# Second layer of the feature MLP turned to hidden-by-batch layout, with an fp32 fold and a separate last-bank path

A Trainium2 kernel in raw Bass, reviewed for correctness before it was run.

## The reference

~~~python
import numpy as np
import jax
import jax.numpy as jnp
def _softmax(x, axis=-1):
    return jax.nn.softmax(x, axis=axis)
def _gelu(x):
    return jax.nn.gelu(x, approximate=True)
def _silu(x):
    return jax.nn.silu(x)
def _sigmoid(x):
    return jax.nn.sigmoid(x)
def _layernorm(x, axis=-1, eps=1e-05):
    m = jnp.mean(x, axis=axis, keepdims=True)
    v = jnp.var(x, axis=axis, keepdims=True)
    return (x - m) / jnp.sqrt(v + eps)
def _scatter_add(tgt, idx, src, axis=0):
    return tgt.at[idx].add(src)
def _segment_sum(src, seg, n):
    return jax.ops.segment_sum(src, seg, n)
kernel_name = 'mk_rec_standalone_d1_rec_r8_39ea29'
def setup_inputs(seed: int=0):
    np.random.seed(seed)
    _w = jnp.asarray
    def _rec_inputs():
        import jax
        import jax.numpy as jnp
        _rk = jax.random.key(seed)
        r_features = jax.random.uniform(jax.random.fold_in(_rk, 1), (512, 2, 5128), jnp.float32, 0.0, 1)
        r_stm = 0.00782532 + 1.00527 * jax.random.normal(jax.random.fold_in(_rk, 2), (512, 2, 1), jnp.float32)
        return (r_features, r_stm)
    r_features, r_stm = _rec_inputs()
    def _L0_rec_setup():
        import jax, jax.numpy as jnp
        import numpy as np
        B, P, NUM_FEATURES, M = (512, 2, 5128, 512)
        key = jax.random.key(seed)
        ks = jax.random.split(key, 8)
        return {'features': jax.random.uniform(ks[0], (B, P, NUM_FEATURES), dtype=jnp.float32), 'stm': jax.random.normal(ks[1], (B, P, 1), dtype=jnp.float32), 'W_ft': jax.random.normal(ks[2], (M, NUM_FEATURES), dtype=jnp.float32) * 0.01, 'b_ft': jax.random.normal(ks[3], (M,), dtype=jnp.float32) * 0.01, 'W1': jax.random.normal(ks[4], (32, 2 * M), dtype=jnp.float32) * 0.05, 'b1': jax.random.normal(ks[5], (32,), dtype=jnp.float32) * 0.05, 'W2': jax.random.normal(ks[6], (1, 32), dtype=jnp.float32) * 0.1, 'b2': jax.random.normal(ks[7], (1,), dtype=jnp.float32) * 0.1}
    _L0_rec_all = _L0_rec_setup()
    _L0_rec_in = {k: v for k, v in _L0_rec_all.items() if k in ('W_ft', 'b_ft', 'W1', 'b1', 'W2', 'b2')}
    del _L0_rec_all
    return {'r_features': r_features, 'r_stm': r_stm, 'L0_rec_W_ft': _L0_rec_in['W_ft'], 'L0_rec_b_ft': _L0_rec_in['b_ft'], 'L0_rec_W1': _L0_rec_in['W1'], 'L0_rec_b1': _L0_rec_in['b1'], 'L0_rec_W2': _L0_rec_in['W2'], 'L0_rec_b2': _L0_rec_in['b2']}
def reference(r_features, r_stm, L0_rec_W_ft, L0_rec_b_ft, L0_rec_W1, L0_rec_b1, L0_rec_W2, L0_rec_b2):
    import jax
    import jax.numpy as jnp
    def _L0_rec_ref(features, stm, W_ft, b_ft, W1, b1, W2, b2):
        import jax, jax.numpy as jnp
        import numpy as np
        B, P, NUM_FEATURES, M = (512, 2, 5128, 512)
        w = jnp.einsum('bpf,mf->bpm', features, W_ft) + b_ft
        accumulator = stm * w
        l1_x = jnp.clip(accumulator, 0.0, 1.0).reshape(features.shape[0], -1)
        l2_x = jnp.clip(l1_x @ W1.T + b1, 0.0, 1.0)
        return l2_x @ W2.T + b2
    y = _L0_rec_ref(r_features, r_stm, L0_rec_W_ft, L0_rec_b_ft, L0_rec_W1, L0_rec_b1, L0_rec_W2, L0_rec_b2)
    return y
_drawn_inputs = setup_inputs
def setup_inputs(seed=0):
    import zlib
    import numpy as np
    out = dict(_drawn_inputs(seed))
    spreads = {}
    factors = {'L0_rec_b_ft': 2.8}
    for name, (base, spread) in spreads.items():
        noise = np.random.default_rng([zlib.crc32(name.encode()), seed]).standard_normal(out[name].shape)
        drawn = base * np.exp(spread * noise) if base else spread * noise
        out[name] = jnp.asarray(drawn.astype(out[name].dtype))
    for name, factor in factors.items():
        out[name] = (out[name] * factor).astype(out[name].dtype)
    return out
~~~

## The kernel before

This version passed the check below.

~~~python
import concourse.bass as bass
from concourse import mybir
from contextlib import ExitStack
def feature_mlp_kernel(
    nc: bass.Bass,
    wx: bass.AP,
    b_ft: bass.AP,
    stm: bass.AP,
    w1: bass.AP,
    b1: bass.AP,
    w2b2: bass.AP,
    out: bass.AP,
):
    fp32 = mybir.dt.float32
    fp32r = mybir.dt.float32r
    bf16 = mybir.dt.bfloat16
    ALU = mybir.AluOpType
    ACT = mybir.ActivationFunctionType
    P = 128
    F, COLS = wx.shape
    M = b_ft.shape[0] * b_ft.shape[1]
    ROWS = stm.shape[1]
    BATCH = ROWS // 2
    N = 512
    MT = M // P
    HALVES = ROWS // N
    BANKS = MT * HALVES
    H2 = w1.shape[2]
    BT = BATCH // P
    TILES = F // P
    REST = F - TILES * P
    RING = 5
    GROUPS = TILES // RING
    CLOSING = 4
    REST_PARTS = 3
    QUAD = 32
    WARM_UPS = 7
    W0 = N
    X0 = (0, N + M)
    assert COLS == M + ROWS and TILES == GROUPS * RING and BATCH == N and REST <= QUAD
    assert CLOSING < RING
    ctx = ExitStack()
    with ctx:
        def sb(name, shape, dt=fp32):
            return ctx.enter_context(nc.sbuf_tensor(name, shape, dt))
        def sem(name):
            return ctx.enter_context(nc.semaphore(name))
        raw = sb("raw", [P, RING, COLS])
        high = sb("high", [P, RING, COLS], fp32r)
        low = sb("low", [P, RING, COLS], fp32r)
        rest_raw = sb("rest_raw", [REST_PARTS * QUAD, COLS])
        rest = sb("rest", [REST_PARTS * QUAD, COLS], fp32r)
        warm = sb("warm", [P, 1, P], bf16)
        b_ft_sb = sb("b_ft_sb", [P, MT])
        stm_sb = sb("stm_sb", [P, ROWS])
        w1_raw = sb("w1_raw", [P, BANKS, H2])
        w1_split = sb("w1_split", [P, BANKS, 2, H2], fp32r)
        b1_row = sb("b1_row", [1, 1, 2 * H2])
        ones = sb("ones", [1, P])
        w2b2_sb = sb("w2b2_sb", [P, 1, H2 + 1])
        scaled = sb("scaled", [P, BANKS, N])
        positive = sb("positive", [P, BANKS, N])
        l1_high = sb("l1_high", [P, BANKS, N], fp32r)
        l1_low = sb("l1_low", [P, BANKS, N], fp32r)
        l2_sum = sb("l2_sum", [P, BT, H2])
        l2 = sb("l2", [P, BT, H2 + 1])
        weighted = sb("weighted", [P, BT, H2 + 1])
        y = sb("y", [P, BT])
        acc = [ctx.enter_context(nc.psum_tensor(f"acc{b}", [P, N], fp32)) for b in range(BANKS)]
        l2_acc = acc[0][:, 0:BT * 2 * H2].rearrange("p (t n) -> p t n", t=BT)
        warm_ready = sem("warm_ready")
        raw_loaded = [sem(f"raw_loaded{s}") for s in range(RING)]
        first_loaded = [sem(f"first_loaded{n}") for n in range(3)]
        first_x_high = sem("first_x_high")
        first_w_high = sem("first_w_high")
        first_low = sem("first_low")
        rest_cleared = sem("rest_cleared")
        rest_loaded = sem("rest_loaded")
        rest_high_ready = sem("rest_high_ready")
        rest_ready = sem("rest_ready")
        high_ready = sem("high_ready")
        low_ready = sem("low_ready")
        tile_used = sem("tile_used")
        constants_loaded = sem("constants_loaded")
        constants_set = sem("constants_set")
        w1_high_ready = sem("w1_high_ready")
        w1_ready = sem("w1_ready")
        bank_done = sem("bank_done")
        scaled_ready = sem("scaled_ready")
        positive_ready = sem("positive_ready")
        l1_high_ready = sem("l1_high_ready")
        l1_ready = sem("l1_ready")
        l2_done = sem("l2_done")
        l2_sum_ready = sem("l2_sum_ready")
        l2_ready = sem("l2_ready")
        weighted_ready = sem("weighted_ready")
        y_ready = sem("y_ready")
        stored = sem("stored")
        CONSTANTS = 5
        CONSTANTS_SET = 3
        def tile_rows(tile):
            return wx[bass.ds(tile * P, P), :]
        block = ctx.enter_context(nc.Block())
        @block.sync
        def _(sp):
            for part, (a, b) in enumerate(((0, W0 + P), (W0 + P, X0[1]), (X0[1], COLS))):
                sp.dma_start(raw[:, 0, a:b], wx[0:P, a:b]).then_inc(first_loaded[part], 16)
            sp.wait_ge(rest_cleared, 1)
            for part in range(REST_PARTS):
                sp.dma_start(rest_raw[part * QUAD:part * QUAD + REST, :], wx[TILES * P:F, :])\
                  .then_inc(rest_loaded, 16)
            for slot in range(1, RING):
                sp.dma_start(raw[:, slot, :], tile_rows(slot)).then_inc(raw_loaded[slot], 16)
            sp.wait_ge(first_low, 3)
            sp.dma_start(raw[:, 0, :], tile_rows(RING)).then_inc(raw_loaded[0], 16)
            for slot in range(1, RING):
                sp.wait_ge(low_ready, slot)
                sp.dma_start(raw[:, slot, :], tile_rows(RING + slot)).then_inc(raw_loaded[slot], 16)
            with sp.Fori(2, GROUPS) as g:
                for slot in range(RING):
                    sp.wait_ge(low_ready, (g - 1) * RING + slot)
                    sp.dma_start(raw[:, slot, :], tile_rows(g * RING + slot)).then_inc(raw_loaded[slot], 16)
            sp.wait_ge(y_ready, 1)
            sp.dma_start(out.rearrange("(p t) o -> p (t o)", t=BT), y[:, :]).then_inc(stored, 16)
            sp.wait_ge(stored, 16)
        @block.gpsimd
        def _(pool):
            pool.memset(rest_raw[:, :], 0.0).then_inc(rest_cleared, 1)
            pool.memset(ones[:, :], 1.0).then_inc(constants_set, 1)
            pool.memset(b1_row[:, :, H2:2 * H2], 0.0).then_inc(constants_set, 1)
            pool.memset(l2[:, :, H2:H2 + 1], 1.0).then_inc(constants_set, 1)
            pool.wait_ge(low_ready, 2)
            pool.dma_start(b_ft_sb[:, :], b_ft).then_inc(constants_loaded, 16)
            pool.dma_start(stm_sb[:, :], stm.to_broadcast([P, ROWS])).then_inc(constants_loaded, 16)
            pool.dma_start(w1_raw[:, :, :], w1).then_inc(constants_loaded, 16)
            pool.dma_start(b1_row[:, 0, 0:H2], b1).then_inc(constants_loaded, 16)
            pool.dma_start(w2b2_sb[:, 0, :], w2b2.to_broadcast([P, H2 + 1])).then_inc(constants_loaded, 16)
        @block.scalar
        def _(act):
            def split_high(slot, a=0, b=COLS):
                return act.activation(high[:, slot, a:b], raw[:, slot, a:b], ACT.Copy)
            act.wait_ge(first_loaded[0], 16)
            split_high(0, X0[0], X0[0] + N).then_inc(first_x_high, 1)
            act.wait_ge(first_loaded[2], 16)
            split_high(0, X0[1], X0[1] + N).then_inc(first_x_high, 1)
            act.wait_ge(rest_loaded, 16 * REST_PARTS)
            act.activation(rest[:, :], rest_raw[:, :], ACT.Copy).then_inc(rest_high_ready, 1)
            for slot in range(1, RING):
                act.wait_ge(raw_loaded[slot], 16)
                split_high(slot).then_inc(high_ready, 1)
            act.wait_ge(raw_loaded[0], 16)
            act.wait_ge(tile_used, 1)
            split_high(0).then_inc(high_ready, 1)
            for slot in range(1, RING):
                act.wait_ge(raw_loaded[slot], 32)
                act.wait_ge(tile_used, slot + 1)
                split_high(slot).then_inc(high_ready, 1)
            with act.Fori(2, GROUPS) as g:
                for slot in range(RING):
                    act.wait_ge(raw_loaded[slot], g * 16 + (16 if slot else 0))
                    act.wait_ge(tile_used, (g - 1) * RING + slot + 1)
                    split_high(slot).then_inc(high_ready, 1)
            act.wait_ge(constants_loaded, 16 * CONSTANTS)
            act.activation(w1_split[:, :, 0, :], w1_raw[:, :, :], ACT.Copy).then_inc(w1_high_ready, 1)
            for bank in range(BANKS):
                act.wait_ge(scaled_ready, bank + 1)
                act.activation(positive[:, bank, :], scaled[:, bank, :], ACT.Relu).then_inc(positive_ready, 1)
        @block.vector
        def _(dve):
            def split_low(slot, a=0, b=COLS):
                return dve.tensor_tensor(low[:, slot, a:b], raw[:, slot, a:b],
                                         high[:, slot, a:b].bitcast(fp32), ALU.subtract)
            dve.memset(warm[:, :, :], 0.0).then_inc(warm_ready, 1)
            dve.wait_ge(first_loaded[0], 16)
            dve.tensor_copy(high[:, 0, W0:W0 + P], raw[:, 0, W0:W0 + P]).then_inc(first_w_high, 1)
            dve.wait_ge(first_loaded[1], 16)
            dve.tensor_copy(high[:, 0, W0 + P:W0 + M], raw[:, 0, W0 + P:W0 + M]).then_inc(first_w_high, 1)
            dve.wait_ge(first_x_high, 1)
            split_low(0, X0[0], X0[0] + N).then_inc(first_low, 1)
            dve.wait_ge(first_w_high, 2)
            split_low(0, W0, W0 + M).then_inc(first_low, 1)
            dve.wait_ge(first_x_high, 2)
            split_low(0, X0[1], X0[1] + N).then_inc(first_low, 1)
            dve.wait_ge(rest_high_ready, 1)
            for part, a, b in ((1, W0, W0 + M), (2, X0[0], X0[0] + N), (2, X0[1], X0[1] + N)):
                rows = slice(part * QUAD, (part + 1) * QUAD)
                dve.tensor_tensor(rest[rows, a:b], rest_raw[rows, a:b],
                                  rest[rows, a:b].bitcast(fp32), ALU.subtract).then_inc(rest_ready, 1)
            for tile in range(1, RING):
                dve.wait_ge(high_ready, tile)
                split_low(tile).then_inc(low_ready, 1)
            with dve.Fori(1, GROUPS) as g:
                for slot in range(RING):
                    dve.wait_ge(high_ready, g * RING + slot)
                    split_low(slot).then_inc(low_ready, 1)
            dve.wait_ge(constants_loaded, 16 * CONSTANTS)
            dve.wait_ge(w1_high_ready, 1)
            dve.tensor_tensor(w1_split[:, :, 1, :], w1_raw[:, :, :], w1_split[:, :, 0, :].bitcast(fp32),
                              ALU.subtract).then_inc(w1_ready, 1)
            for bank in range(BANKS):
                half, m = divmod(bank, MT)
                dve.wait_ge(bank_done, bank + 1)
                dve.scalar_tensor_tensor(scaled[:, bank, :], acc[bank][:, :], b_ft_sb[:, m:m + 1],
                                         stm_sb[:, half * N:(half + 1) * N], ALU.add, ALU.mult)\
                   .then_inc(scaled_ready, 1)
                dve.wait_ge(scaled_ready, bank + 1)
                dve.tensor_scalar(l1_high[:, bank, :], scaled[:, bank, :], 0.0, 1.0, ALU.max, ALU.min)\
                   .then_inc(l1_high_ready, 1)
                dve.wait_ge(positive_ready, bank + 1)
                dve.wait_ge(l1_high_ready, bank + 1)
                dve.scalar_tensor_tensor(l1_low[:, bank, :], positive[:, bank, :], 1.0,
                                         l1_high[:, bank, :].bitcast(fp32), ALU.min, ALU.subtract)\
                   .then_inc(l1_ready, 1)
            dve.wait_ge(l2_done, 1)
            dve.reduce_sum(l2_sum[:, :, :], l2_acc.rearrange("p t (s n) -> p t n s", s=2),
                           axis=mybir.AxisListType.X).then_inc(l2_sum_ready, 1)
            dve.wait_ge(l2_sum_ready, 1)
            dve.wait_ge(constants_set, CONSTANTS_SET)
            dve.tensor_scalar(l2[:, :, 0:H2], l2_sum[:, :, :], 0.0, 1.0, ALU.max, ALU.min).then_inc(l2_ready, 1)
            dve.wait_ge(l2_ready, 1)
            dve.tensor_tensor(weighted[:, :, :], l2[:, :, :], w2b2_sb[:, :, :].to_broadcast([P, BT, H2 + 1]),
                              ALU.mult).then_inc(weighted_ready, 1)
            dve.wait_ge(weighted_ready, 1)
            dve.reduce_sum(y[:, :], weighted[:, :, :], axis=mybir.AxisListType.X).then_inc(y_ready, 1)
        @block.tensor
        def _(pe):
            def product(bank, w, x, start=False, stop=False):
                half, m = divmod(bank, MT)
                return pe.matmul(acc[bank][:, :], w[:, W0 + m * P:W0 + (m + 1) * P],
                                 x[:, X0[half]:X0[half] + N], start=start, stop=stop)
            def feature_tile(slot):
                for m in range(MT):
                    for x in (high, low):
                        for half in range(HALVES):
                            product(half * MT + m, high[:, slot, :], x[:, slot, :])
                    for half in range(HALVES):
                        last = product(half * MT + m, low[:, slot, :], high[:, slot, :])
                return last
            pe.wait_ge(warm_ready, 1)
            for _ in range(WARM_UPS):
                pe.matmul(acc[BANKS - 1][:, :], warm[:, 0, :], warm[:, :, :].to_broadcast([P, N // P, P]), start=True, stop=True)
            pe.wait_ge(first_x_high, 1)
            for m in range(MT):
                if m < 2:
                    pe.wait_ge(first_w_high, m + 1)
                product(m, high[:, 0, :], high[:, 0, :], start=True)
            pe.wait_ge(first_low, 1)
            for m in range(MT):
                product(m, high[:, 0, :], low[:, 0, :])
            pe.wait_ge(first_low, 2)
            for m in range(MT):
                product(m, low[:, 0, :], high[:, 0, :])
            pe.wait_ge(first_x_high, 2)
            for m in range(MT):
                product(MT + m, high[:, 0, :], high[:, 0, :], start=True)
                product(MT + m, low[:, 0, :], high[:, 0, :])
            pe.wait_ge(first_low, 3)
            for m in range(MT):
                last = product(MT + m, high[:, 0, :], low[:, 0, :])
            last.then_inc(tile_used, 1)
            pe.wait_ge(rest_ready, 3)
            for bank in range(BANKS):
                product(bank, rest[:, :], rest[:, :])
            for slot in range(1, RING):
                pe.wait_ge(low_ready, slot)
                feature_tile(slot).then_inc(tile_used, 1)
            with pe.Fori(1, GROUPS - 1) as g:
                for slot in range(RING):
                    pe.wait_ge(low_ready, g * RING + slot)
                    feature_tile(slot).then_inc(tile_used, 1)
            for slot in range(RING - CLOSING):
                pe.wait_ge(low_ready, (GROUPS - 1) * RING + slot)
                feature_tile(slot).then_inc(tile_used, 1)
            def second_layer(bank):
                for l1, ready in ((l1_high, l1_high_ready), (l1_low, l1_ready)):
                    pe.wait_ge(ready, bank + 1)
                    for t in range(BT):
                        closes = bank == BANKS - 1 and l1 is l1_low and t == BT - 1
                        last = pe.matmul(l2_acc[:, t, :], l1[:, bank, t * P:(t + 1) * P],
                                         w1_split[:, bank, :, :].rearrange("p s n -> p (s n)"),
                                         start=False, stop=closes)
                return last
            for bank in range(BANKS):
                for slot in range(RING - CLOSING, RING):
                    if bank == 0:
                        pe.wait_ge(low_ready, (GROUPS - 1) * RING + slot)
                    product(bank, high[:, slot, :], high[:, slot, :])
                    product(bank, high[:, slot, :], low[:, slot, :])
                    last = product(bank, low[:, slot, :], high[:, slot, :], stop=slot == RING - 1)
                last.then_inc(bank_done, 1)
                if bank == 1:
                    pe.wait_ge(scaled_ready, 1)
                    pe.wait_ge(constants_set, CONSTANTS_SET)
                    pe.wait_ge(constants_loaded, 16 * CONSTANTS)
                    pe.matmul(l2_acc, ones[:, :], b1_row[:, :, :].to_broadcast([1, BT, 2 * H2]),
                              start=True, stop=False)
                    pe.wait_ge(w1_ready, 1)
                if bank >= 1:
                    second_layer(bank - 1)
            second_layer(BANKS - 1).then_inc(l2_done, 1)
def kernel(r_features, r_stm, L0_rec_W_ft, L0_rec_b_ft, L0_rec_W1, L0_rec_b1, L0_rec_W2, L0_rec_b2):
    import numpy as np
    import concourse.bacc as bacc
    from concourse.bass_utils import run_bass_kernel_spmd
    x, s, w_ft, b_ft, w1, b1, w2, b2 = (np.asarray(a) for a in (
        r_features, r_stm, L0_rec_W_ft, L0_rec_b_ft, L0_rec_W1, L0_rec_b1, L0_rec_W2, L0_rec_b2))
    batch, sides, features = x.shape
    m = w_ft.shape[0]
    p = 128
    t = batch // p
    x_t = x.reshape(p, t, sides, features).transpose(3, 2, 1, 0).reshape(features, sides * batch)
    stm = s.reshape(p, t, sides).transpose(2, 1, 0).reshape(1, sides * batch)
    arrays = {
        "wx": np.concatenate([x_t[:, :batch], w_ft.T, x_t[:, batch:]], axis=1),
        "b_ft": b_ft.reshape(m // p, p).T,
        "stm": stm,
        "w1": w1.reshape(w1.shape[0], sides * m // p, p).transpose(2, 1, 0),
        "b1": b1.reshape(1, -1),
        "w2b2": np.concatenate([w2, b2.reshape(1, 1)], axis=1),
    }
    arrays = {name: np.ascontiguousarray(a) for name, a in arrays.items()}
    nc = bacc.Bacc("TRN2", target_bir_lowering=False, num_devices=1)
    args = [nc.dram_tensor(name, a.shape, mybir.dt.from_np(a.dtype), kind="ExternalInput").ap()
            for name, a in arrays.items()]
    out = nc.dram_tensor("y_out", (batch, 1), mybir.dt.float32, kind="ExternalOutput").ap()
    feature_mlp_kernel(nc, *args, out)
    r = run_bass_kernel_spmd(nc, [arrays], core_ids=[0])
    return r.results[0]["y_out"]
~~~

## The change

The second layer now uses the split `w1` as the stationary operand and streams 512 batch columns, so each of the first seven banks costs two wide matmuls instead of eight narrow ones. ScalarE adds `b1` while it evacuates that [64, 512] sum. A matmul against two stacked identities then adds the high and low weight halves and turns the result back to batch-on-partition layout. The eighth bank skips the high/low split: it is clipped in two halves and multiplied in plain fp32 into the same accumulator, and each earlier bank's second-layer work is issued before the next bank's final products.

~~~diff
--- before.py
+++ after.py
@@ -8,8 +8,9 @@
     stm: bass.AP,
     w1: bass.AP,
     b1: bass.AP,
     w2b2: bass.AP,
+    fold: bass.AP,
     out: bass.AP,
 ):
     fp32 = mybir.dt.float32
     fp32r = mybir.dt.float32r
@@ -24,8 +25,9 @@
     N = 512
     MT = M // P
     HALVES = ROWS // N
     BANKS = MT * HALVES
+    LAST = BANKS - 1
     H2 = w1.shape[2]
     BT = BATCH // P
     TILES = F // P
     REST = F - TILES * P
@@ -54,21 +56,23 @@
         b_ft_sb = sb("b_ft_sb", [P, MT])
         stm_sb = sb("stm_sb", [P, ROWS])
         w1_raw = sb("w1_raw", [P, BANKS, H2])
         w1_split = sb("w1_split", [P, BANKS, 2, H2], fp32r)
-        b1_row = sb("b1_row", [1, 1, 2 * H2])
-        ones = sb("ones", [1, P])
+        b1_sb = sb("b1_sb", [2 * H2, 1])
+        fold_sb = sb("fold_sb", [2 * H2, H2])
         w2b2_sb = sb("w2b2_sb", [P, 1, H2 + 1])
         scaled = sb("scaled", [P, BANKS, N])
-        positive = sb("positive", [P, BANKS, N])
-        l1_high = sb("l1_high", [P, BANKS, N], fp32r)
-        l1_low = sb("l1_low", [P, BANKS, N], fp32r)
-        l2_sum = sb("l2_sum", [P, BT, H2])
+        positive = sb("positive", [P, LAST, N])
+        l1_high = sb("l1_high", [P, LAST, N], fp32r)
+        l1_low = sb("l1_low", [P, LAST, N], fp32r)
+        l1_last = sb("l1_last", [P, N])
+        l2_turned = sb("l2_turned", [2 * H2, N])
         l2 = sb("l2", [P, BT, H2 + 1])
         weighted = sb("weighted", [P, BT, H2 + 1])
         y = sb("y", [P, BT])
         acc = [ctx.enter_context(nc.psum_tensor(f"acc{b}", [P, N], fp32)) for b in range(BANKS)]
-        l2_acc = acc[0][:, 0:BT * 2 * H2].rearrange("p (t n) -> p t n", t=BT)
+        l2_acc_turned = acc[0][0:2 * H2, :]
+        l2_acc = acc[1][:, 0:BT * H2].rearrange("p (t n) -> p t n", t=BT)
         warm_ready = sem("warm_ready")
         raw_loaded = [sem(f"raw_loaded{s}") for s in range(RING)]
         first_loaded = [sem(f"first_loaded{n}") for n in range(3)]
         first_x_high = sem("first_x_high")
@@ -89,16 +93,18 @@
         scaled_ready = sem("scaled_ready")
         positive_ready = sem("positive_ready")
         l1_high_ready = sem("l1_high_ready")
         l1_ready = sem("l1_ready")
+        l1_last_ready = sem("l1_last_ready")
+        l2_turned_done = sem("l2_turned_done")
+        l2_turned_ready = sem("l2_turned_ready")
         l2_done = sem("l2_done")
-        l2_sum_ready = sem("l2_sum_ready")
         l2_ready = sem("l2_ready")
         weighted_ready = sem("weighted_ready")
         y_ready = sem("y_ready")
         stored = sem("stored")
-        CONSTANTS = 5
-        CONSTANTS_SET = 3
+        CONSTANTS = 6
+        CONSTANTS_SET = 2
         def tile_rows(tile):
             return wx[bass.ds(tile * P, P), :]
         block = ctx.enter_context(nc.Block())
         @block.sync
@@ -125,16 +131,15 @@
             sp.wait_ge(stored, 16)
         @block.gpsimd
         def _(pool):
             pool.memset(rest_raw[:, :], 0.0).then_inc(rest_cleared, 1)
-            pool.memset(ones[:, :], 1.0).then_inc(constants_set, 1)
-            pool.memset(b1_row[:, :, H2:2 * H2], 0.0).then_inc(constants_set, 1)
             pool.memset(l2[:, :, H2:H2 + 1], 1.0).then_inc(constants_set, 1)
             pool.wait_ge(low_ready, 2)
             pool.dma_start(b_ft_sb[:, :], b_ft).then_inc(constants_loaded, 16)
             pool.dma_start(stm_sb[:, :], stm.to_broadcast([P, ROWS])).then_inc(constants_loaded, 16)
             pool.dma_start(w1_raw[:, :, :], w1).then_inc(constants_loaded, 16)
-            pool.dma_start(b1_row[:, 0, 0:H2], b1).then_inc(constants_loaded, 16)
+            pool.dma_start(b1_sb[0:H2, :], b1).then_inc(constants_loaded, 16)
+            pool.dma_start(fold_sb[:, :], fold).then_inc(constants_loaded, 16)
             pool.dma_start(w2b2_sb[:, 0, :], w2b2.to_broadcast([P, H2 + 1])).then_inc(constants_loaded, 16)
         @block.scalar
         def _(act):
             def split_high(slot, a=0, b=COLS):
@@ -161,17 +166,21 @@
                     act.wait_ge(tile_used, (g - 1) * RING + slot + 1)
                     split_high(slot).then_inc(high_ready, 1)
             act.wait_ge(constants_loaded, 16 * CONSTANTS)
             act.activation(w1_split[:, :, 0, :], w1_raw[:, :, :], ACT.Copy).then_inc(w1_high_ready, 1)
-            for bank in range(BANKS):
+            for bank in range(LAST):
                 act.wait_ge(scaled_ready, bank + 1)
                 act.activation(positive[:, bank, :], scaled[:, bank, :], ACT.Relu).then_inc(positive_ready, 1)
+            act.wait_ge(l2_turned_done, 1)
+            act.wait_ge(constants_set, CONSTANTS_SET)
+            act.activation(l2_turned[:, :], l2_acc_turned, ACT.Identity, bias=b1_sb[:, :]).then_inc(l2_turned_ready, 1)
         @block.vector
         def _(dve):
             def split_low(slot, a=0, b=COLS):
                 return dve.tensor_tensor(low[:, slot, a:b], raw[:, slot, a:b],
                                          high[:, slot, a:b].bitcast(fp32), ALU.subtract)
             dve.memset(warm[:, :, :], 0.0).then_inc(warm_ready, 1)
+            dve.memset(b1_sb[H2:2 * H2, :], 0.0).then_inc(constants_set, 1)
             dve.wait_ge(first_loaded[0], 16)
             dve.tensor_copy(high[:, 0, W0:W0 + P], raw[:, 0, W0:W0 + P]).then_inc(first_w_high, 1)
             dve.wait_ge(first_loaded[1], 16)
             dve.tensor_copy(high[:, 0, W0 + P:W0 + M], raw[:, 0, W0 + P:W0 + M]).then_inc(first_w_high, 1)
@@ -203,21 +212,23 @@
                 dve.scalar_tensor_tensor(scaled[:, bank, :], acc[bank][:, :], b_ft_sb[:, m:m + 1],
                                          stm_sb[:, half * N:(half + 1) * N], ALU.add, ALU.mult)\
                    .then_inc(scaled_ready, 1)
                 dve.wait_ge(scaled_ready, bank + 1)
+                if bank == LAST:
+                    continue
                 dve.tensor_scalar(l1_high[:, bank, :], scaled[:, bank, :], 0.0, 1.0, ALU.max, ALU.min)\
                    .then_inc(l1_high_ready, 1)
                 dve.wait_ge(positive_ready, bank + 1)
                 dve.wait_ge(l1_high_ready, bank + 1)
                 dve.scalar_tensor_tensor(l1_low[:, bank, :], positive[:, bank, :], 1.0,
                                          l1_high[:, bank, :].bitcast(fp32), ALU.min, ALU.subtract)\
                    .then_inc(l1_ready, 1)
+            for a in range(0, N, N // 2):
+                dve.tensor_scalar(l1_last[:, a:a + N // 2], scaled[:, LAST, a:a + N // 2], 0.0, 1.0,
+                                  ALU.max, ALU.min).then_inc(l1_last_ready, 1)
             dve.wait_ge(l2_done, 1)
-            dve.reduce_sum(l2_sum[:, :, :], l2_acc.rearrange("p t (s n) -> p t n s", s=2),
-                           axis=mybir.AxisListType.X).then_inc(l2_sum_ready, 1)
-            dve.wait_ge(l2_sum_ready, 1)
             dve.wait_ge(constants_set, CONSTANTS_SET)
-            dve.tensor_scalar(l2[:, :, 0:H2], l2_sum[:, :, :], 0.0, 1.0, ALU.max, ALU.min).then_inc(l2_ready, 1)
+            dve.tensor_scalar(l2[:, :, 0:H2], l2_acc, 0.0, 1.0, ALU.max, ALU.min).then_inc(l2_ready, 1)
             dve.wait_ge(l2_ready, 1)
             dve.tensor_tensor(weighted[:, :, :], l2[:, :, :], w2b2_sb[:, :, :].to_broadcast([P, BT, H2 + 1]),
                               ALU.mult).then_inc(weighted_ready, 1)
             dve.wait_ge(weighted_ready, 1)
@@ -273,32 +284,36 @@
                 feature_tile(slot).then_inc(tile_used, 1)
             def second_layer(bank):
                 for l1, ready in ((l1_high, l1_high_ready), (l1_low, l1_ready)):
                     pe.wait_ge(ready, bank + 1)
-                    for t in range(BT):
-                        closes = bank == BANKS - 1 and l1 is l1_low and t == BT - 1
-                        last = pe.matmul(l2_acc[:, t, :], l1[:, bank, t * P:(t + 1) * P],
-                                         w1_split[:, bank, :, :].rearrange("p s n -> p (s n)"),
-                                         start=False, stop=closes)
+                    last = pe.matmul(l2_acc_turned, w1_split[:, bank, :, :].rearrange("p s n -> p (s n)"),
+                                     l1[:, bank, :], start=bank == 0 and l1 is l1_high,
+                                     stop=bank == LAST - 1 and l1 is l1_low)
                 return last
             for bank in range(BANKS):
                 for slot in range(RING - CLOSING, RING):
                     if bank == 0:
                         pe.wait_ge(low_ready, (GROUPS - 1) * RING + slot)
+                    if bank == 1 and slot == RING - 1:
+                        pe.wait_ge(w1_ready, 1)
+                    if bank >= 1 and slot == RING - 1:
+                        last = second_layer(bank - 1)
+                        if bank == LAST:
+                            last.then_inc(l2_turned_done, 1)
                     product(bank, high[:, slot, :], high[:, slot, :])
                     product(bank, high[:, slot, :], low[:, slot, :])
                     last = product(bank, low[:, slot, :], high[:, slot, :], stop=slot == RING - 1)
                 last.then_inc(bank_done, 1)
-                if bank == 1:
-                    pe.wait_ge(scaled_ready, 1)
-                    pe.wait_ge(constants_set, CONSTANTS_SET)
-                    pe.wait_ge(constants_loaded, 16 * CONSTANTS)
-                    pe.matmul(l2_acc, ones[:, :], b1_row[:, :, :].to_broadcast([1, BT, 2 * H2]),
-                              start=True, stop=False)
-                    pe.wait_ge(w1_ready, 1)
-                if bank >= 1:
-                    second_layer(bank - 1)
-            second_layer(BANKS - 1).then_inc(l2_done, 1)
+            pe.wait_ge(constants_loaded, 16 * CONSTANTS)
+            pe.wait_ge(l2_turned_ready, 1)
+            for t in range(BT):
+                pe.matmul(l2_acc[:, t, :], l2_turned[:, t * P:(t + 1) * P], fold_sb[:, :], start=t == 0, stop=False)
+            for t in range(BT):
+                if t % (BT // 2) == 0:
+                    pe.wait_ge(l1_last_ready, 2 * t // BT + 1)
+                last = pe.matmul(l2_acc[:, t, :], l1_last[:, t * P:(t + 1) * P], w1_raw[:, LAST, :],
+                                 start=False, stop=t == BT - 1)
+            last.then_inc(l2_done, 1)
 def kernel(r_features, r_stm, L0_rec_W_ft, L0_rec_b_ft, L0_rec_W1, L0_rec_b1, L0_rec_W2, L0_rec_b2):
     import numpy as np
     import concourse.bacc as bacc
     from concourse.bass_utils import run_bass_kernel_spmd
@@ -314,10 +329,11 @@
         "wx": np.concatenate([x_t[:, :batch], w_ft.T, x_t[:, batch:]], axis=1),
         "b_ft": b_ft.reshape(m // p, p).T,
         "stm": stm,
         "w1": w1.reshape(w1.shape[0], sides * m // p, p).transpose(2, 1, 0),
-        "b1": b1.reshape(1, -1),
+        "b1": b1.reshape(-1, 1),
         "w2b2": np.concatenate([w2, b2.reshape(1, 1)], axis=1),
+        "fold": np.tile(np.eye(w1.shape[0], dtype=np.float32), (2, 1)),
     }
     arrays = {name: np.ascontiguousarray(a) for name, a in arrays.items()}
     nc = bacc.Bacc("TRN2", target_bir_lowering=False, num_devices=1)
     args = [nc.dram_tensor(name, a.shape, mybir.dt.from_np(a.dtype), kind="ExternalInput").ap()
~~~

## The check

The check is the build for the chip, then a run in the instruction-level simulator with its race detector on. The run must end, and the outputs must be finite and agree with the reference within bounds. The ways it can end:

A. it passes
B. a data race: two accesses to the same memory (SBUF, PSUM or DRAM) that nothing orders, a PSUM bank conflict among them
C. a semaphore race: a wait that different increments can meet, or an increment or clear that is not ordered with a wait and can change what the wait sees
D. deadlock or hang: instructions wait on each other for ever, whether the build finds the cycle, the simulator stops, or the run times out
E. NaN or inf turns up in an output or on the way
F. wrong values: finite, but they differ from the reference by more than the check allows
G. a read of memory that was never written or still holds another tile's data, or an access out of bounds
H. the build refuses the kernel: no space, an operand or instruction that the hardware rules do not allow, or a check of the builder such as low-precision accumulation
I. the chip stops the program with an error

## The review, before the run

Sizes: MT=4, BANKS=8, LAST=7, H2=32, BT=4, N=512, RING=5, GROUPS=8. The feature loops and their `tile_used`, `high_ready` and `low_ready` counts are unchanged.

**PSUM reuse, acc[0].** `l2_acc_turned = acc[0][0:2 * H2, :]` is first written by `second_layer(0)`, at bank 1, slot 4. PE waits for `l1_high_ready` 1. DVE issues that increment after `dve.wait_ge(scaled_ready, bank + 1)`, so its read of acc[0] has completed. The old direct PE wait on `scaled_ready` is gone, but this chain replaces it. `start` is true only for bank 0 with `l1_high` and covers all 512 columns on partitions 0–63. The other thirteen matmuls accumulate, and the stop falls on bank 6 with `l1_low`. ACT reads only after `l2_turned_done`, which sits on that last matmul.

**PSUM reuse, acc[1].** DVE's read of acc[1] precedes `l1_high_ready` 2, which PE waited on in `second_layer(1)`. The fold matmuls use `start=t == 0` only. By the Trainium skill's PSUM page, a start clears the written-bits of the whole 2 KiB bank on the quadrants written, here all four. Slices t=1..3 therefore find clear bits and overwrite, and the `l1_last` matmuls then add. Starting on every t would also work here, since each slice is complete at the fold. One stop on a subregion already closed the group in the earlier version.

**Bank conflicts.** While ACT reads acc[0], PE writes acc[7] or waits, and DVE reads acc[7] only after `bank_done` 8. While PE writes acc[1], DVE may be in acc[7]. No two engines share a bank.

**Deadlock.** At bank b≥1, slot 4, PE waits for `l1_ready` b. That needs `bank_done` b, already signalled, and ACT's `positive` b-1, which needs only `scaled_ready`. `w1_ready` needs `constants_loaded` 96 and ACT's copy, neither of which depends on the closing loop. At the tail, ACT needs `l2_turned_done`, issued before PE waits on `l2_turned_ready`. No cycle.

**Counts.**
- `constants_loaded`: six DMAs of 16 against waits of 96.
- `constants_set`: one Pool memset and one DVE memset against waits of 2. The semaphore now has two producers, but the wait equals the total, so no subset can meet it.
- `l1_last_ready`: two increments from DVE in order. The wait is 1 at t=0 and `2 * 2 // 4 + 1` = 2 at t=2, matching columns 0–255 and 256–511.
- `positive_ready`, `l1_high_ready` and `l1_ready` reach 7, and no wait exceeds 7.

**Initialisation.** `b1_sb` rows 0–31 come from the DMA and rows 32–63 from the DVE memset. ACT waits for both before using it as bias. `fold_sb` and `w1_raw` are covered by PE's `constants_loaded` wait. `l2`'s ones column is covered by `constants_set`. `l1_last` reads `scaled[:, LAST]` after `scaled_ready` 8, because the wait precedes the `continue`.

**Layout and values.** Row s*32+n of `l2_turned` holds weight part s of hidden unit n. `np.tile(np.eye(32), (2, 1))` is [64, 32] and sums the two parts. The bias sits only on the first 32 rows, so it is added once. Output slice t, partition p is batch column t*128+p, as before. Banks 0–6 keep all four high/low products. Bank 7 uses unsplit fp32 on both operands, so it loses nothing.

**Operand rules.** The wide matmul is fp32r with K=128, M=64, 512 columns and output partition 0. The fold has K=64 in fp32, and no matmul mixes fp32 with fp32r. ACT reads PSUM with a [64, 1] bias. The DVE memset starts at partition 32. SBUF use stays near 170 KiB per partition.

**Least trust.** The `start=t == 0` fold group depends on whole-bank bit clearing, and the fp32r matmul with 64 stationary columns has no precedent in the earlier version. The PSUM page speaks of float32r matmuls forcing the full column group, which suggests that a narrower M is legal. The two-producer `constants_set` comes next.

A 82%, B 3%, C 3%, D 1%, E 1%, F 4%, G 1%, H 4%, I 1%.

Forecast: A

## The result

The version passed the check.

## An earlier try

An earlier version of this change failed with a data race:

~~~text
RaceCondition: Serialization hazard (Pool instruction with Q7 core 2 writing SBUF partitions 32-47 then Pool instruction with Q7 core 0 writing SBUF partitions 32-47): the earlier instruction is Pool instruction #5 and engine Pool is only synchronized with Pool instructions through #4 when the current instruction issues; two Q7 cores both reading, or both writing, the same 16 SBUF partitions at the same time can corrupt data and hang the Pool engine (seen on trn2 hardware). Make the Pool engine wait for the earlier instruction's completion before it issues the current one.
Earlier instruction:
I-147 :  PL Memset out=[dt.float32@rest_raw_set:[[1536, 96], [1, 1536]]] mode=Const constant=0  update:S[rest_cleared]++1
Current instruction:
I-148 :  PL Memset out=[dt.float32@b1_sb_set+32:[[1, 32], [1, 1]]] mode=Const constant=0  update:S[constants_set]++1
~~~

From that version to this one:

~~~diff
--- before.py
+++ after.py
@@ -132,7 +132,6 @@
         @block.gpsimd
         def _(pool):
             pool.memset(rest_raw[:, :], 0.0).then_inc(rest_cleared, 1)
-            pool.memset(b1_sb[H2:2 * H2, :], 0.0).then_inc(constants_set, 1)
             pool.memset(l2[:, :, H2:H2 + 1], 1.0).then_inc(constants_set, 1)
             pool.wait_ge(low_ready, 2)
             pool.dma_start(b_ft_sb[:, :], b_ft).then_inc(constants_loaded, 16)
@@ -180,6 +179,7 @@
                 return dve.tensor_tensor(low[:, slot, a:b], raw[:, slot, a:b],
                                          high[:, slot, a:b].bitcast(fp32), ALU.subtract)
             dve.memset(warm[:, :, :], 0.0).then_inc(warm_ready, 1)
+            dve.memset(b1_sb[H2:2 * H2, :], 0.0).then_inc(constants_set, 1)
             dve.wait_ge(first_loaded[0], 16)
             dve.tensor_copy(high[:, 0, W0:W0 + P], raw[:, 0, W0:W0 + P]).then_inc(first_w_high, 1)
             dve.wait_ge(first_loaded[1], 16)
~~~

## Why

**Pool memsets.** This place is decided by a run. The earlier try cleared the lower half of the bias on Pool, directly after `pool.memset(rest_raw[:, :], 0.0)`. The detector reported "Q7 core 2 writing SBUF partitions 32-47 then Pool instruction with Q7 core 0 writing SBUF partitions 32-47". The two tensors share no bytes, but they share partitions.

The Trainium skill's GPSIMD page says the cores are not held together between consecutive Pool instructions. The message has core 0 writing partition 32 in an instruction that starts at partition 32. This fits cores being counted from the instruction's start partition, and not from partition 0.

The passing version issues `dve.memset(b1_sb[H2:2 * H2, :], 0.0)` on VectorE. Pool keeps memsets of `rest_raw` (96 partitions) and `l2` (128), both starting at partition 0, so each core stays on the same partitions. In the version before the change every Pool memset started at partition 0 too. The memset's move is the only difference printed between failure and pass.

**The moved memset's consumer.** ACT reads `bias=b1_sb[:, :]` on 64 partitions. Rows 0–31 come from a DMA, covered by ACT's earlier `constants_loaded` wait. Rows 32–63 are covered by `act.wait_ge(constants_set, CONSTANTS_SET)`. There are two increments and the wait asks for 2, so both must have arrived. A value of 1 would let the DVE memset alone satisfy DVE's own wait on `constants_set`, and leave DVE's read of `l2`'s ones column unordered against the Pool memset (not run).

**Reuse of acc[0].** DVE reads bank 0, waits for its own `scaled_ready`, and only then issues the instruction that raises `l1_high_ready`. PE waits for that count before the first matmul into `l2_acc_turned`. This replaces the deleted direct wait on `scaled_ready`. Only `bank == 0 and l1 is l1_high` starts the group. A start for every bank would drop the earlier banks' sums (not run).

**Reuse of acc[1].** The same chain at count 2 has been waited on by `second_layer(1)`. The fold uses `start=t == 0`. That start clears the written-bits of the whole bank, so slices 1 to 3 overwrite and set their bits, and the `l1_last` matmuls add to all four. With a start on every t, the start of t=3 would leave the bits of slices 0 to 2 clear. Their `l1_last` matmuls would then overwrite the fold and lose banks 0–6 and the bias (not run).

**Last bank.** DVE clips columns 0–255 and then 256–511. The wait `2 * t // BT + 1` is 1 at t=0 and 2 at t=2, so each pair of slices reads a finished half. A single wait of 1 would leave t=2 and t=3 unordered against the second clip (not run).

**Counts.** Six constant DMAs give 96, and `CONSTANTS = 6` asks for 96. A value of 5 could let a wait pass before all six transfers have landed (not run).

**Values.** Row s·32+n of the turned sum holds part s of unit n. The stacked identities add the two parts, and the bias sits on one part only.

**Not settled.** The pass does not show how much error margin remains in the fp32 fold and the unsplit last bank. It also does not show whether the version is faster.

## On a chip

A simulator pass leaves open the accuracy of the plain fp32 fold and of the unsplit last bank on the tensor engine, and whether the turned layout saves time. This rests on nothing shown: no chip run appears above. The Pool hazard of the earlier try is different, because its tool message says that this kind of hazard was seen on trn2 hardware.

## The review in hindsight

The forecast was right. What decided it was following the `scaled_ready` to `l1_high_ready` chain that replaced the deleted wait, together with the counts for `constants_loaded`, `constants_set` and `l1_last_ready`.

One sentence is wrong: "Starting on every t would also work here, since each slice is complete at the fold." The slices are not complete at the fold, because the `l1_last` matmuls follow with `start=False`. By the clearing rule quoted two sentences earlier, a start at t=3 would clear the bits of slices 0 to 2, and those matmuls would overwrite. In the printed issue order `start=t == 0` is needed for correct values.

The review also passed over Pool-to-Pool ordering. It listed the two producers of `constants_set` as a weak point, but never compared which cores serve the two Pool memsets left back to back. Both start at partition 0, which closes the question. That was the place where the earlier try failed.

"so it loses nothing" about the fp32 last bank was asserted without support. The pass shows only that the error stays within bounds.

## What to carry to other kernels

When consecutive Pool instructions have no wait between them, compare their start partitions even if they touch different tensors. In the run above, a memset starting at partition 32 after one starting at 0 was a race. Moving a memset to another engine can give a semaphore two producers, as it did here, so check that every wait on it asks for the full total, or that different increments cannot meet it. Where several accumulation groups share a PSUM bank and later matmuls still add to them, check that the start falls on the first matmul issued in each bank and quadrant and on no later one, and that the groups use disjoint columns, because a start clears the written-bits of the whole bank in the quadrants it writes.
